# A change to a kernel

A Trainium2 kernel in raw Bass. Each change is traced through the code before it is run; then its result is given, and at the end why.

## The inputs

The reference program's inputs, by name, type and shape:

~~~text
L0_attn_x: float32 [16, 512, 256]
L0_attn_Wr: float32 [256, 256]
L0_attn_Wk: float32 [256, 256]
L0_attn_Wv: float32 [256, 256]
L0_attn_Wo: float32 [256, 256]
L0_attn_W1: float32 [1024, 256]
L0_attn_b1: float32 [1024]
L0_attn_W2: float32 [256, 1024]
L0_attn_b2: float32 [256]
L0_attn_ln1_g: float32 [256]
L0_attn_ln1_b: float32 [256]
L0_attn_ln2_g: float32 [256]
L0_attn_ln2_b: float32 [256]
L0_ffn_We: float32 [8, 256, 256]
L0_ffn_be: float32 [8, 256]
L0_ffn_Wg: float32 [256, 8]
L0_ffn_bg: float32 [8]
~~~

## The kernel

This version passes the check below. Parts that the changes do not touch are left out, as marked.

~~~python
from contextlib import ExitStack
import concourse.bass as bass
from concourse import mybir
F32 = mybir.dt.float32
F32R = mybir.dt.float32r
U32 = mybir.dt.uint32
ALU = mybir.AluOpType
ACT = mybir.ActivationFunctionType
P = 128
B, T, D, F, E = 16, 512, 256, 1024, 8
STEPS = 16
N = STEPS * B
CHUNKS = T // STEPS
TILES = N // P
DK = D // P
FK = F // P
RKV_TILES = 3 * DK
EPS = 1e-5
THRESHOLD = 2.0
# ... lines 20 to 22 left out
COLS = COL_H2 + DK * B
LAG_RKV = -1
LAG_Y = 1
LAG_S = 3
LAG_Z = 5
LAG_M = 6
LAG_F = 7
LIF_BEATS = CHUNKS + 4
FIRST_STEADY = LAG_F
UNROLL = 4
STEADY_TURNS = (CHUNKS - 1 + LAG_RKV + 1 - FIRST_STEADY) // UNROLL
FIRST_DRAIN = FIRST_STEADY + UNROLL * STEADY_TURNS
LAST_FULL = CHUNKS - 1 + LAG_Y
# ... lines 36 to 42 left out
C_BEXP = C_BE2 + D
C_ALL = C_BEXP + D
PIECE = DK * D
PIECE0 = DK * (D + E)
W1_PIECES = DK * F // PIECE
# ... lines 48 to 63 stand in the diff
    @property
    def edge(self):
        return self.turn is None and (self.k < FIRST_STEADY or self.k > LAST_FULL)
    def value(self, per, lag, add=0):
        n = per * (self.k - lag) + add
        return n if self.turn is None else self.turn * (UNROLL * per) + n
    def has(self, lag):
        return self.turn is not None or 0 <= self.k - lag < CHUNKS
    def lif(self):
        return self.turn is not None or 0 <= self.k < LIF_BEATS
    def chunk(self, lag):
        return self.value(1, lag)
    def slot(self, lag, slots):
        return (self.k - lag) % slots
    def fills(self, add=0):
        if self.turn is not None:
            return self.turn * (UNROLL * 8) + 8 * self.k - 4 + add
        done = lambda lag: min(max(self.k - lag, 0), CHUNKS)
        return 3 * done(LAG_RKV) + 4 * done(LAG_Y) + done(LAG_S) + add
    def loads(self, lag, slots):
        n = 16 * ((self.k - lag) // slots + 1)
        return n if self.turn is None else self.turn * (16 * UNROLL // slots) + n
def some(n):
    return not isinstance(n, int) or n > 0
def build(nc, x_T, x_tok, w_rkv, w_o, w_1, w_2, w_e0, w_e, consts, out):
    with ExitStack() as ctx:
        def sb(name, shape, dt=F32):
# ... lines 91 to 97 stand in the diff
        we0_hi, we0_lo = sb("we0_hi", [P, PIECE0], F32R), sb("we0_lo", [P, PIECE0], F32R)
        we_hi, we_lo = sb("we_hi", [P, E - 1, PIECE], F32R), sb("we_lo", [P, E - 1, PIECE], F32R)
        cst = sb("cst", [P, C_ALL])
# ... lines 101 to 112 stand in the diff
        y = sb("y", [P, DK * N])
        v_spikes = y[:].rearrange("p (t c) -> p t c", t=STEPS)
        x1n = sb("x1n", [P, TILES, D])
        x1 = sb("x1", [P, 4, DK, N])
        x1_hi, x1_lo = sb("x1_hi", [P, DK, N], F32R), sb("x1_lo", [P, DK, N], F32R)
        s1 = sb("s1", [P, FK, N], F32R)
        z = sb("z", [P, DK, N])
        xb = sb("xb", [P, TILES, D])
        w = sb("w", [P, TILES, D])
        x3 = sb("x3", [P, TILES, D])
# ... lines 123 to 126 left out
        res = sb("res", [P, TILES, D])
        logit = sb("logit", [P, TILES, E])
        top = sb("top", [P, TILES, 8])
        top_at = sb("top_at", [P, TILES, 8], U32)
        top_atf = sb("top_atf", [P, TILES, 2])
        gdiff, gexp = sb("gdiff", [P, TILES]), sb("gexp", [P, TILES])
# ... lines 133 to 149 stand in the diff
        xt_loaded = [sem("xt_loaded0"), sem("xt_loaded1")]
        xa_loaded, xb_loaded = sem("xa_loaded"), sem("xb_loaded")
        out_stored = sem("out_stored")
        vec_set, pool_set = sem("vec_set"), sem("pool_set")
        proj_filled, proj_read = sem("proj_filled"), sem("proj_read")
        lif = sem("lif")
        y_steps, attn_done, ln1_steps = sem("y_steps"), sem("attn_done"), sem("ln1_steps")
        x1T_done, x1_ready, x1_lo_ready = sem("x1T_done"), sem("x1_ready"), sem("x1_lo_ready")
        s1_ready = sem("s1_ready")
        z_ready, zT_done, xb_ready = sem("z_ready"), sem("zT_done"), sem("xb_ready")
        ln2_steps, ln3_steps = sem("ln2_steps"), sem("ln3_steps")
        x3T_done, x3_hi_ready, x3_lo_ready = sem("x3T_done"), sem("x3_hi_ready"), sem("x3_lo_ready")
        rstd_ready = [sem(f"rstd_ready{i}") for i in range(4)]
        e0_done, expert_done = sem("e0_done"), sem("expert_done")
# ... lines 164 to 172 stand in the diff
                return w_1[:, s], w1_hi[:, s], w1_lo[:, s], PIECE
            p -= W1_PIECES
# ... lines 175 to 184 left out
        def run_beats(eng, beat):
# ... lines 186 to 190 left out
            for k in range(FIRST_DRAIN, LAST_BEAT + 1):
                beat(Beat(k))
        block = ctx.enter_context(nc.Block())
# ... lines 194 to 210 stand in the diff
                        if some(p - RAW_SLOTS + 1):
                            sp.wait_ge(split_lo, p - RAW_SLOTS + 1)
                        sp.dma_start(term[:, p % RAW_SLOTS, 0:n], src).then_inc(raw_loaded[p % RAW_SLOTS], 16)
                if b.has(LAG_Y - 1):
                    if some(b.value(LN1_STEPS, LAG_Y, 1)):
                        sp.wait_ge(ln1_steps, b.value(LN1_STEPS, LAG_Y, 1))
                    sp.dma_start(xa[:], x_tok[b.chunk(LAG_Y - 1)]).then_inc(xa_loaded, 16)
                if b.has(LAG_Z - 1):
# ... lines 219 to 229 stand in the diff
                mm, n = None, 3 * len(parts)
                i = 0
                for a_hi, a_lo, b_hi, b_lo in parts:
                    for lhs, rhs in ((a_hi, b_hi), (a_lo, b_hi), (a_hi, b_lo)):
                        mm = pe.matmul(dst, lhs, rhs, start=(i == 0), stop=(i == n - 1))
                        i += 1
                return mm
            def proj_bank(b, fill):
                if some(b.fills(fill - 1)):
# ... lines 239 to 258 stand in the diff
                                       wo[:, k, :], start=(k == 0), stop=(k == DK - 1))
                mm.then_inc(attn_done, 1)
            def transpose4(dst, src_tile, done):
                for i in range(2):
                    for j in range(2):
                        mm = pe.transpose(dst[:, i, j * P:(j + 1) * P], src_tile(i, j), ident)
                mm.then_inc(done, 1)
            def w2(b, fill):
                bank = proj_bank(b, fill)
# ... lines 268 to 280 left out
                        def cols(k):
                            c = k * F + (2 * f + e) * P
                            return slice(c, c + P)
# ... lines 284 to 299 left out
            def expert(b, e):
                if some(b.value(E - 1, LAG_M, e - 2)):
                    pe.wait_ge(term_ready, b.value(E - 1, LAG_M, e - 2))
                bank = (b.slot(LAG_M, 2) * (E - 1) + e - 1) % 2
                for j in range(TILES):
                    mm = split_product(ps_e[:, bank, j, :],
                                       [(*x3_tile(b, LAG_M, k, j), we_hi[:, e - 1, k * D:(k + 1) * D],
                                         we_lo[:, e - 1, k * D:(k + 1) * D]) for k in range(DK)])
# ... lines 308 to 322 stand in the diff
                if b.has(LAG_F):
                    pe.wait_ge(fin_steps, b.value(FIN_STEPS, LAG_F, 1))
                transpose4(ps_zx, lambda j, k: z[:, k, j * P:(j + 1) * P], zT_done)
            def beat(b):
                edge = b.edge
                if b.has(LAG_Z) and edge:
# ... lines 329 to 338 stand in the diff
                if b.has(LAG_M) and edge:
                    if b.k == LAG_M:
                        pe.wait_ge(split_lo, PIECES)
# ... lines 342 to 348 stand in the diff
                        pe.wait_ge(split_lo, W1_PIECES + W2_PIECES)
                    w2(b, fill)
                    fill += 1
                if b.has(LAG_Y):
                    pe.wait_ge(ln1_steps, b.value(LN1_STEPS, LAG_Y, LN1_STEPS))
                    transpose4(ps_attn, lambda k, j: x1n[:, j, k * P:(k + 1) * P], x1T_done)
                if b.has(LAG_M):
# ... lines 356 to 373 stand in the diff
            def copy(out_, in_):
                return nc.scalar.activation(out_, in_, ACT.Identity)
# ... lines 376 to 382 stand in the diff
                    copy(v, ps_proj[:, bank, 0:tiles, :].rearrange("p g (t b) -> p g t b", b=B)).then_inc(proj_read, 1)
                    return
                for e in range(tiles):
                    last = nc.scalar.activation(dst[:, :, col + e * B:col + (e + 1) * B],
                                                ps_proj[:, bank, e, :].rearrange("p (t b) -> p t b", b=B),
                                                ACT.Identity, bias=cst[:, bias + e:bias + e + 1])
                last.then_inc(proj_read, 1)
            def read_x1(b):
# ... lines 391 to 396 left out
                for k in range(DK):
                    nc.scalar.activation(x1[:, slot, k, :], ps_attn[:, k, :], ACT.Identity,
                                         bias=cst[:, C_BE1 + k:C_BE1 + k + 1],
                                         scale=cst[:, C_G1 + k:C_G1 + k + 1]).then_inc(x1_ready, 1)
                act.wait_ge(x1_ready, b.value(3, LAG_Y, 2))
                copy(x1_hi[:], x1[:, slot]).then_inc(x1_ready, 1)
            def read_expert(b, e):
                slot = (e - 1) % RAW_SLOTS
                act.wait_ge(expert_done, b.value(E - 1, LAG_M, e))
                if e <= 3:
                    if some(b.value(SUM_STEPS, LAG_F, 1)):
                        act.wait_ge(sum_steps, b.value(SUM_STEPS, LAG_F, e + 3))
# ... lines 409 to 434 stand in the diff
                    read_x1(b)
                if b.has(LAG_M):
# ... lines 437 to 465 stand in the diff
            def spikes_view(slot, tile, tiles):
# ... lines 467 to 481 stand in the diff
            def plain(b):
                if b.turn is not None:
                    dve.sem_inc(dve_waited, 1)
            def z_sum(b, k):
# ... lines 486 to 526 left out
            def bn_aggr(b, ln, steps, per, lag, done):
                after(steps, per, lag, b, done)
                plain(b)
                for j in range(TILES):
                    v.bn_aggr(mv[ln][:, j, :], stats[ln][:, j, :]).then_inc(steps, 1)
            def normalise(b, ln, dst, src, steps, lag):
                dve.wait_ge(rstd_ready[ln], b.value(2, lag, 2))
# ... lines 534 to 539 stand in the diff
                if some(b.value(1, LAG_Y)):
# ... lines 541 to 546 stand in the diff
                v.scalar_tensor_tensor(out=w[:, j, :], in0=w[:, j, :], scalar=rstd[1][:, j:j + 1],
                                       in1=xb[:, j, :], op0=ALU.mult, op1=ALU.add).then_inc(ln2_steps, 1)
            def x3_low(b):
# ... lines 550 to 555 left out
            def gate_stage(b, step):
# ... lines 557 to 588 left out
                if step in (7, 8):
                    chain(10)
                    if step == 7:
                        if some(b.value(E - 1, LAG_M + 2, E - 1)):
                            dve.wait_ge(term_ready, b.value(E - 1, LAG_M + 2, E - 1))
                        if some(b.value(1, LAG_M + 2, 1)):
                            dve.wait_ge(gateT_done, b.value(1, LAG_M + 2, 1))
                    dst, at, weight = ((gate[:, gslot], 0, g1st), (gate_b[:], 1, g2nd))[step - 7]
                    for j in range(TILES):
                        v.tensor_scalar(dst[:, j, :], cst[:, C_IOTA:C_IOTA + E], top_atf[:, j, at:at + 1],
                                        weight[:, j:j + 1], ALU.is_equal, ALU.mult).then_inc(gate_steps, 1)
# ... lines 600 to 608 stand in the diff
                                       scalar=gate[:, b.slot(LAG_M, 2), j, 0:1], in1=x3[:, j, :],
                                       op0=ALU.mult, op1=ALU.add).then_inc(e0_added, 1)
            def fin_stage(b, step):
                chain = lambda n: after(fin_steps, FIN_STEPS, LAG_F, b, n)
                if step == 0:
                    dve.wait_ge(bias_done, b.value(1, LAG_F, 1))
                    dve.wait_ge(e0_added, b.value(2, LAG_F, 2))
                    v.tensor_tensor(acc[:], acc[:], ps_zx[:], ALU.add).then_inc(fin_steps, 1)
                if step == 1:
                    dve.wait_ge(sum_steps, b.value(SUM_STEPS, LAG_F, SUM_STEPS))
                    for j in range(TILES):
                        bn_stats(3, j, res[:, j, :], fin_steps)
# ... lines 621 to 627 stand in the diff
                    if slot == at["z_sum"]:
                        z_sum(b, 0)
                        z_sum(b, 1)
                if b.has(LAG_Y):
# ... lines 632 to 638 stand in the diff
                if b.has(LAG_Z):
                    for j in range(TILES):
# ... lines 641 to 646 left out
                if b.has(LAG_Y):
# ... lines 648 to 654 left out
                    if slot == at["ln1_aggr"]:
                        bn_aggr(b, 0, ln1_steps, LN1_STEPS, LAG_Y, 3)
# ... lines 657 to 663 stand in the diff
                    for j in range(TILES):
                        if slot == at["ln2_scale"][j]:
# ... lines 666 to 678 left out
                    if slot == at["ln3_aggr"]:
                        bn_aggr(b, 2, ln3_steps, LN3_STEPS, LAG_Z, 2)
                if b.has(LAG_M):
# ... lines 682 to 693 stand in the diff
                    if slot == at["fin_aggr"]:
# ... lines 695 to 701 stand in the diff
                    return 0, COLS
                has = [0 <= b.k - lag < CHUNKS for lag in (0, 2, 4)]
                edges = [0, COL_H1, COL_H2, COLS]
                return edges[has.index(True)], edges[3 - has[::-1].index(True)]
# ... lines 706 to 712 stand in the diff
            def beat(b):
                if 0 < b.k <= LIF_BEATS:
                    dve.wait_ge(lif, b.value(2 * STEPS, 0))
                side(b, -1)
                if b.lif():
# ... lines 718 to 725 stand in the diff
                        lif_reset(b, t, c0, c1)
                        side(b, 2 * t + 1)
# ... lines 728 to 740 stand in the diff
            g = nc.gpsimd
            def plain(b):
# ... lines 743 to 750 left out
            def spikes_h1(b, part):
                if part == 0:
                    if some(b.value(2 * STEPS, 0)):
                        pool.wait_ge(lif, b.value(2 * STEPS, 0))
                    if some(b.fills()):
                        pool.wait_ge(proj_filled, b.fills())
                    plain(b)
                for e in range(2):
                    ft = 2 * part + e
                    last = g.tensor_scalar(s1[:, ft, :].rearrange("p (t b) -> p t b", b=B),
# ... lines 761 to 766 stand in the diff
                    if some(b.value(SUM_STEPS, lag)):
                        pool.wait_ge(sum_steps, b.value(SUM_STEPS, lag))
                    first = term[:, 0, 0:PIECE]
                else:
                    pool.wait_ge(sum_steps, b.value(SUM_STEPS, lag, e - 2))
                    first = psum_terms[:].rearrange("p j d -> p (j d)")
                g.tensor_tensor(psum_terms[:].rearrange("p j d -> p (j d)"), first,
                                term[:, (e - 1) % RAW_SLOTS, 0:PIECE], ALU.add).then_inc(sum_steps, 1)
            def add_all(b):
                pool.wait_ge(sum_steps, b.value(SUM_STEPS, LAG_F, SUM_STEPS - 1))
                pool.wait_ge(fin_steps, b.value(FIN_STEPS, LAG_F, 1))
# ... lines 778 to 818 stand in the diff
                        _, hi, lo, n = pieces_of(p)
                        pool.wait_ge(split_hi, p + 1)
                        g.tensor_tensor(lo, term[:, p % RAW_SLOTS, 0:n], hi.bitcast(F32),
# ... lines 822 to 828 stand in the diff
    import concourse.bacc as bacc
    from concourse.bass_utils import run_bass_kernel_spmd
    a = {k: np.asarray(v) for k, v in inputs.items()}
    x = a["L0_attn_x"]
    by_time = x.transpose(1, 0, 2).reshape(CHUNKS, N, D)
# ... lines 834 to 842 stand in the diff
        wide(np.arange(E, dtype=np.float32)), np.eye(P, dtype=np.float32),
        wide(a["L0_attn_ln2_g"]), wide(a["L0_attn_ln2_b"]), bias_rows], axis=1)
# ... lines 845 to 851 stand in the diff
        "w_e0": k_first(np.concatenate([we[0], a["L0_ffn_Wg"]], axis=1)).reshape(P, PIECE0),
        "w_e": np.stack([k_first(we[e]).reshape(P, PIECE) for e in range(1, E)]),
# ... lines 854 to 865 left out
~~~

## The check

Each version is built for the chip and then run in the instruction-level simulator with its race detector on. The run must end, and the outputs must be finite and agree with the reference within bounds. A version can fail by a data race, a semaphore race, a deadlock, NaN or inf, wrong values, a read of memory that it has not written, or a refusal by the build. The simulator fills memory that was never written with NaN and refuses most reads of bytes that still belong to an earlier tile. The race detector takes semaphore waits and drains, with what follows from them, as order. Queue order serves between TensorE's matmuls and transposes, except in the row-tile case below; on another engine it does not order a compute instruction's write after an earlier compute instruction's read, whatever the distance. It also counts as data races, when nothing orders them, two engines on one PSUM bank and 32-partition quadrant, reads included; two matmuls from different row tiles of one tiling mode into one bank and quadrant; and two Pool instructions in which different Q7 cores both read or both write the same 16 partitions, the cores being counted from each operand's start partition. A wait on an engine's compute instruction covers its earlier compute instructions. Most reads of SBUF or PSUM bytes last written under another tensor's name are refused, padding included.

## Change 1, to the kernel above

~~~diff
--- before.py
+++ after.py
@@ -48,16 +48,21 @@
 W2_PIECES = FK * D // PIECE
 PIECES = W1_PIECES + W2_PIECES + E
 RAW_SLOTS = 4
-STEADY = dict(z_sum=0, y=(1, 2, 3, 4, 5), fin_sum=6, gate=(7, 8, 9, 10, 15, 16, 17, 19, 20, 21),
-              ln1_sum=11, ln1_stats=(12, 13), ln1_aggr=14, ln1_norm=18,
-              ln2_stats=(15, 16), ln2_aggr=17, ln2_scale=(22, 23), ln2_add=24,
-              ln3_stats=25, ln3_aggr=26, add_e0=(26, 27), ln3_norm=28,
-              fin_stats=29, fin_aggr=30, x3_low=31, fin_norm=31)
-EDGE = dict(z_sum=-1, y=(-1,) * 5, fin_sum=0, gate=(4, 5, 6, 7, 10, 11, 12, 14, 15, 16),
+ROW_HH, ROW_LH, ROW_HL = 0, 32, 64
+STACK = ROW_HL + E
+DVE_SPIKES = 2
+STEADY = dict(y=(0, 1, 2, 3, 4), z_sum=5, spikes_h1=6, fin_sum=15,
+              gate=(6, 8, 9, 10, 12, 13, 14, 15, 16, 17, 18, 20), add_e0=(18, 22),
+              ln1_sum=7, ln1_stats=(8, 9), ln1_aggr=10, ln1_norm=14,
+              ln2_stats=(11, 12), ln2_aggr=13, ln2_scale=(16, 17), ln2_add=19,
+              ln3_stats=20, ln3_aggr=21, ln3_shift=24, x3_low=30,
+              fin_stats=25, fin_aggr=26, fin_shift=28)
+EDGE = dict(z_sum=-1, y=(-1,) * 5, spikes_h1=-1, fin_sum=0,
+            gate=(4, 5, 6, 7, 10, 11, 12, 14, 15, 16, 17, 18), add_e0=(19, 20),
             ln1_sum=4, ln1_stats=(5, 6), ln1_aggr=7, ln1_norm=12,
             ln2_stats=(0, 1), ln2_aggr=2, ln2_scale=(8, 9), ln2_add=13,
-            ln3_stats=17, ln3_aggr=18, add_e0=(19, 20), ln3_norm=24,
-            fin_stats=25, fin_aggr=26, x3_low=31, fin_norm=31)
+            ln3_stats=17, ln3_aggr=18, ln3_shift=24, x3_low=31,
+            fin_stats=25, fin_aggr=26, fin_shift=31)
 class Beat:
     def __init__(self, k, turn=None):
         self.k, self.turn = k, turn
@@ -91,7 +96,8 @@
             return ctx.enter_context(nc.sbuf_tensor(name, shape, dt))
         def sem(name):
             return ctx.enter_context(nc.semaphore(name))
-        wrkv = sb("wrkv", [P, DK, RKV_TILES * P])
+        wrkv_raw = sb("wrkv_raw", [P, 3, DK * D])
+        wrkv_hi, wrkv_lo = sb("wrkv_hi", [P, 3, DK * D], F32R), sb("wrkv_lo", [P, 3, DK * D], F32R)
         wo = sb("wo", [P, DK, D])
         w1_hi, w1_lo = sb("w1_hi", [P, DK * F], F32R), sb("w1_lo", [P, DK * F], F32R)
         w2_hi, w2_lo = sb("w2_hi", [P, FK * D], F32R), sb("w2_lo", [P, FK * D], F32R)
@@ -101,12 +107,14 @@
         ident = cst[:, C_ID:C_ID + P]
         ln2_gain = cst[:, C_G2:C_G2 + D]
         ln2_bias = cst[:, C_BE2:C_BE2 + D]
-        expert_bias = cst[0:E, C_BEXP:C_BEXP + D]
+        bias_raw = cst[0:STACK, C_BEXP:C_BEXP + D]
+        bias_stack = sb("bias_stack", [STACK, D], F32R)
         decay = sb("decay", [P, DK * B, STEPS])
         neg_half = sb("neg_half", [P, TILES])
-        X = sb("X", [P, 2, STEPS, COLS])
         U = sb("U", [P, 2, STEPS, COLS])
+        V = sb("V", [P, COLS])
         xt = sb("xt", [P, 2, DK, N])
+        x_hi, x_lo = sb("x_hi", [P, DK, N], F32R), sb("x_lo", [P, DK, N], F32R)
         xa = sb("xa", [P, TILES, D])
         h = sb("h", [P, DK * B, STEPS])
         h_last = sb("h_last", [P, DK * B])
@@ -133,17 +141,23 @@
         gden, g1st, g2nd = sb("gden", [P, TILES]), sb("g1st", [P, TILES]), sb("g2nd", [P, TILES])
         gate_b = sb("gate_b", [P, TILES, E])
         gate = sb("gate", [P, 2, TILES, E])
-        gate_T = sb("gate_T", [E, TILES, P])
+        gate_parts = sb("gate_parts", [P, TILES, STACK], F32R)
+        gate_T = sb("gate_T", [STACK, TILES, P], F32R)
         stats = [sb(f"stats{i}", [P, TILES, 6]) for i in range(4)]
         mv = [sb(f"mv{i}", [P, TILES, 2]) for i in range(4)]
         veps = [sb(f"veps{i}", [P, TILES]) for i in range(4)]
+        shift = [sb(f"shift{i}", [P, TILES]) for i in range(4)]
         rstd = [sb(f"rstd{i}", [P, TILES]) for i in range(4)]
         ps_proj = ctx.enter_context(nc.psum_tensor("ps_proj", [P, 2, 2, N], F32))
         ps_attn = ctx.enter_context(nc.psum_tensor("ps_attn", [P, 2, 256], F32))
         ps_zx = ctx.enter_context(nc.psum_tensor("ps_zx", [P, 2, 256], F32))
         ps_e0 = ctx.enter_context(nc.psum_tensor("ps_e0", [P, TILES, 512], F32))
         ps_e = ctx.enter_context(nc.psum_tensor("ps_e", [P, 2, TILES, D], F32))
-        fixed_loaded = sem("fixed_loaded")
+        consts_loaded = sem("consts_loaded")
+        wrkv_loaded = [sem(f"wrkv_loaded{f}") for f in range(3)]
+        wrkv_hi_ready, wrkv_lo_ready = sem("wrkv_hi_ready"), sem("wrkv_lo_ready")
+        x_hi_ready, x_lo_ready = sem("x_hi_ready"), sem("x_lo_ready")
+        bias_hi_ready, bias_lo_ready = sem("bias_hi_ready"), sem("bias_lo_ready")
         wo_loaded = sem("wo_loaded")
         raw_loaded = [sem(f"raw_loaded{i}") for i in range(RAW_SLOTS)]
         split_hi, split_lo = sem("split_hi"), sem("split_lo")
@@ -164,9 +178,10 @@
         gate_steps, gexp_ready = sem("gate_steps"), sem("gexp_ready")
         gateT_done, gateT_ready, bias_done = sem("gateT_done"), sem("gateT_ready"), sem("bias_done")
         e0_added, term_ready, sum_steps = sem("e0_added"), sem("term_ready"), sem("sum_steps")
-        fin_steps = sem("fin_steps")
+        fin_steps, x3_ready, res_ready = sem("fin_steps"), sem("x3_ready"), sem("res_ready")
         dve_waited, pool_waited = sem("dve_waited"), sem("pool_waited")
-        Y_STEPS, LN1_STEPS, LN2_STEPS, LN3_STEPS, GATE_STEPS, FIN_STEPS, SUM_STEPS = 7, 7, 8, 6, 15, 7, 7
+        Y_STEPS, LN1_STEPS, LN2_STEPS, LN3_STEPS, GATE_STEPS, FIN_STEPS, SUM_STEPS = 7, 7, 8, 5, 17, 6, 7
+        GATES_DONE = 15
         def pieces_of(p):
             if p < W1_PIECES:
                 s = slice(p * PIECE, (p + 1) * PIECE)
@@ -194,17 +209,18 @@
         @block.sync
         def _(sp):
             def load_xt(b):
-                if b.turn is not None or b.k - LAG_RKV >= 2:
-                    if some(Beat(b.k - 1, b.turn).fills()):
-                        sp.wait_ge(proj_filled, Beat(b.k - 1, b.turn).fills())
+                if some(b.value(1, LAG_RKV + 1)):
+                    sp.wait_ge(x_lo_ready, b.value(1, LAG_RKV + 1))
                 s = b.slot(LAG_RKV, 2)
                 sp.dma_start(xt[:, s], x_T[b.chunk(LAG_RKV)]).then_inc(xt_loaded[s], 16)
-            sp.dma_start(wrkv[:], w_rkv).then_inc(fixed_loaded, 16)
-            sp.dma_start(cst[:], consts).then_inc(fixed_loaded, 16)
-            sp.dma_start(wo[:], w_o).then_inc(wo_loaded, 16)
+            for f in range(3):
+                sp.dma_start(wrkv_raw[:, f, :], w_rkv[f]).then_inc(wrkv_loaded[f], 16)
             def beat(b):
                 if b.has(LAG_RKV):
                     load_xt(b)
+                if b.turn is None and b.k == LAG_RKV:
+                    sp.dma_start(cst[:], consts).then_inc(consts_loaded, 16)
+                    sp.dma_start(wo[:], w_o).then_inc(wo_loaded, 16)
                 if b.turn is None:
                     for p in pieces_in(b.k):
                         src, _, _, n = pieces_of(p)
@@ -219,11 +235,7 @@
                     if some(b.value(LN2_STEPS, LAG_Z, LN2_STEPS)):
                         sp.wait_ge(ln2_steps, b.value(LN2_STEPS, LAG_Z, LN2_STEPS))
                     sp.dma_start(xb[:], x_tok[b.chunk(LAG_Z - 1)]).then_inc(xb_loaded, 16)
-                if b.has(LAG_F):
-                    sp.wait_ge(fin_steps, b.value(FIN_STEPS, LAG_F, FIN_STEPS))
-                    sp.dma_start(out[b.chunk(LAG_F)], res[:]).then_inc(out_stored, 16)
             run_beats(sp, beat)
-            sp.wait_ge(out_stored, 16 * CHUNKS)
         @block.tensor
         def _(pe):
             def split_product(dst, parts, k0=True, last_k=True):
@@ -239,20 +251,26 @@
                     pe.wait_ge(proj_read, b.fills(fill - 1))
                 base = b.fills() if b.turn is None else 0
                 return (base + fill) % 2
-            def rkv(b):
-                pe.wait_ge(xt_loaded[b.slot(LAG_RKV, 2)], b.loads(LAG_RKV, 2))
-                for f in range(3):
-                    bank = proj_bank(b, f)
-                    for e in range(2):
-                        for k in range(DK):
-                            c = (2 * f + e) * P
-                            mm = pe.matmul(ps_proj[:, bank, e, :], wrkv[:, k, c:c + P],
-                                           xt[:, b.slot(LAG_RKV, 2), k, :], start=(k == 0), stop=(k == DK - 1))
-                    mm.then_inc(proj_filled, 1)
+            def rkv(b, f):
+                if f == 0:
+                    pe.wait_ge(x_lo_ready, b.value(1, LAG_RKV, 1))
+                if b.turn is None and b.k == LAG_RKV:
+                    pe.wait_ge(wrkv_lo_ready, f + 1)
+                bank = proj_bank(b, f)
+                for e in range(2):
+                    def cols(k):
+                        c = k * D + e * P
+                        return slice(c, c + P)
+                    mm = split_product(ps_proj[:, bank, e, :],
+                                       [(wrkv_hi[:, f, cols(k)], wrkv_lo[:, f, cols(k)], x_hi[:, k, :], x_lo[:, k, :])
+                                        for k in range(DK)])
+                mm.then_inc(proj_filled, 1)
             def attn(b):
                 pe.wait_ge(y_steps, b.value(Y_STEPS, LAG_Y, Y_STEPS))
                 if some(b.value(3, LAG_Y)):
                     pe.wait_ge(x1_ready, b.value(3, LAG_Y))
+                if some(b.value(1, LAG_M)):
+                    pe.wait_ge(gateT_ready, b.value(1, LAG_M))
                 for j in range(TILES):
                     for k in range(DK):
                         mm = pe.matmul(ps_attn[:, j, :], y[:, k * N + j * P:k * N + (j + 1) * P],
@@ -308,15 +326,17 @@
                 mm.then_inc(expert_done, 1)
             def gates_T(b):
                 pe.wait_ge(gate_steps, b.value(GATE_STEPS, LAG_M, GATE_STEPS))
-                if b.has(LAG_Z):
-                    pe.wait_ge(x3_lo_ready, b.value(1, LAG_Z, 1))
                 for j in range(TILES):
-                    mm = pe.transpose(ps_zx[0:E, j, 0:P], gate[:, b.slot(LAG_M, 2), j, :], ident)
+                    mm = pe.transpose(ps_attn[0:STACK, j, 0:P], gate_parts[:, j, :].bitcast(F32), ident)
                 mm.then_inc(gateT_done, 1)
             def biases(b):
                 pe.wait_ge(gateT_ready, b.value(1, LAG_M, 1))
+                if b.has(LAG_Z):
+                    pe.wait_ge(x3_lo_ready, b.value(1, LAG_Z, 1))
+                if b.turn is None and b.k == LAG_M:
+                    pe.wait_ge(bias_lo_ready, 1)
                 for j in range(TILES):
-                    mm = pe.matmul(ps_zx[:, j, :], gate_T[:, j, :], expert_bias, start=True, stop=True)
+                    mm = pe.matmul(ps_zx[:, j, :], gate_T[:, j, :], bias_stack[:], start=True, stop=True)
                 mm.then_inc(bias_done, 1)
             def z_T(b):
                 pe.wait_ge(z_ready, b.value(2, LAG_Z, 2))
@@ -329,10 +349,11 @@
                     z_T(b)
                 if b.has(LAG_M) and not edge:
                     expert0(b)
+                if b.has(LAG_RKV) and not edge:
+                    rkv(b, 0)
                 if b.has(LAG_Y):
                     if b.turn is None and b.k == LAG_Y:
                         pe.wait_ge(wo_loaded, 16)
-                        pe.wait_ge(split_lo, W1_PIECES)
                     attn(b)
                 if b.has(LAG_Z) and not edge:
                     z_T(b)
@@ -342,7 +363,9 @@
                     expert0(b)
                 fill = 0
                 if b.has(LAG_RKV):
-                    rkv(b)
+                    for f in range(3):
+                        if f or edge:
+                            rkv(b, f)
                     fill += 3
                 if b.has(LAG_S):
                     if b.turn is None and b.k == LAG_S:
@@ -356,18 +379,20 @@
                     expert(b, 1)
                     expert(b, 2)
                 if b.has(LAG_Y):
+                    if b.turn is None and b.k == LAG_Y:
+                        pe.wait_ge(split_lo, W1_PIECES)
                     w1(b, fill)
+                if b.has(LAG_M):
+                    expert(b, 3)
                 if b.has(LAG_Z):
-                    pe.wait_ge(ln3_steps, b.value(LN3_STEPS, LAG_Z, LN3_STEPS))
+                    pe.wait_ge(x3_ready, b.value(1, LAG_Z, 1))
                     transpose4(ps_zx, lambda k, j: x3[:, j, k * P:(k + 1) * P], x3T_done)
                 if b.has(LAG_M):
-                    expert(b, 3)
                     gates_T(b)
-                    expert(b, 4)
+                    for e in range(4, E):
+                        expert(b, e)
                     biases(b)
-                    for e in range(5, E):
-                        expert(b, e)
-            pe.wait_ge(fixed_loaded, 32)
+            pe.wait_ge(consts_loaded, 16)
             run_beats(pe, beat)
         @block.scalar
         def _(act):
@@ -376,7 +401,7 @@
             def to_lif(b, fill, col, tiles, bias):
                 base = b.fills() if b.turn is None else 0
                 bank = (base + fill) % 2
-                dst = X[:, (b.k + 1) % 2, :, :]
+                dst = U[:, (b.k + 1) % 2, :, :]
                 act.wait_ge(proj_filled, b.fills(fill + 1))
                 if bias is None:
                     v = dst[:, :, col:col + tiles * B].rearrange("p t (g b) -> p g t b", b=B)
@@ -409,26 +434,40 @@
                 else:
                     act.wait_ge(sum_steps, b.value(SUM_STEPS, LAG_M, max(e - 5, 1)))
                 if e == 1:
-                    act.wait_ge(gate_steps, b.value(GATE_STEPS, LAG_M, GATE_STEPS))
+                    act.wait_ge(gate_steps, b.value(GATE_STEPS, LAG_M, GATES_DONE))
                 bank = (b.slot(LAG_M, 2) * (E - 1) + e - 1) % 2
                 for j in range(TILES):
                     last = nc.scalar.activation(term[:, slot, j * D:(j + 1) * D], ps_e[:, bank, j, :],
                                                 ACT.Identity, scale=gate[:, b.slot(LAG_M, 2), j, e:e + 1])
                 last.then_inc(term_ready, 1)
+            def split_x(b):
+                act.wait_ge(xt_loaded[b.slot(LAG_RKV, 2)], b.loads(LAG_RKV, 2))
+                if some(b.fills()):
+                    act.wait_ge(proj_filled, b.fills())
+                copy(x_hi[:], xt[:, b.slot(LAG_RKV, 2)]).then_inc(x_hi_ready, 1)
+            def normalised(ln, dst, src):
+                for j in range(TILES):
+                    last = nc.scalar.activation(dst[:, j, :], src[:, j, :], ACT.Identity,
+                                                bias=shift[ln][:, j:j + 1], scale=rstd[ln][:, j:j + 1])
+                return last
             def beat(b):
                 if b.turn is None and b.k == LAG_M:
                     act.wait_ge(split_lo, PIECES)
+                if b.has(LAG_RKV):
+                    split_x(b)
+                fill = 0
+                if b.has(LAG_RKV):
+                    if b.has(LAG_Y):
+                        act.wait_ge(y_steps, b.value(Y_STEPS, LAG_Y, Y_STEPS))
+                    for f in range(3):
+                        to_lif(b, f, 2 * f * B, 2, None)
+                    fill += 3
                 if b.has(LAG_M):
                     act.wait_ge(gate_steps, b.value(GATE_STEPS, LAG_M, 7))
                     nc.scalar.activation(gexp[:], gdiff[:], ACT.Exp).then_inc(gexp_ready, 1)
-                if 0 <= b.k <= LIF_BEATS:
-                    act.wait_ge(lif, b.value(2 * STEPS, 0, 1 if b.lif() else 0))
-                fill = 0
-                if b.has(LAG_RKV):
-                    for f in range(3):
-                        to_lif(b, f, 2 * f * B, 2, None)
-                    fill += 3
                 if b.has(LAG_S):
+                    if b.has(LAG_Z):
+                        act.wait_ge(z_ready, b.value(2, LAG_Z, 2))
                     to_lif(b, fill, COL_H2, 2, C_B2)
                     fill += 1
                 if b.has(LAG_Y):
@@ -437,29 +476,49 @@
                     read_expert(b, 1)
                     read_expert(b, 2)
                 if b.has(LAG_Y):
+                    if b.has(LAG_S):
+                        act.wait_ge(s1_ready, b.value(FK, LAG_S, FK))
                     for f in range(4):
                         to_lif(b, fill + f, COL_H1 + 2 * f * B, 2, C_B1 + 2 * f)
+                if b.has(LAG_Z):
+                    act.wait_ge(ln3_steps, b.value(LN3_STEPS, LAG_Z, LN3_STEPS))
+                    if b.has(LAG_M):
+                        act.wait_ge(e0_added, b.value(2, LAG_M, 2))
+                    if some(b.value(1, LAG_Z)):
+                        act.wait_ge(x3T_done, b.value(1, LAG_Z))
+                    normalised(2, x3, w).then_inc(x3_ready, 1)
+                if b.has(LAG_M):
+                    read_expert(b, 3)
                 if b.has(LAG_Z):
                     act.wait_ge(x3T_done, b.value(1, LAG_Z, 1))
                     if some(b.value(E - 1, LAG_Z + 2, E - 1)):
                         act.wait_ge(expert_done, b.value(E - 1, LAG_Z + 2, E - 1))
                     copy(x3_hi[:, b.slot(LAG_Z, 2)], ps_zx[:]).then_inc(x3_hi_ready, 1)
                 if b.has(LAG_M):
-                    read_expert(b, 3)
                     act.wait_ge(gateT_done, b.value(1, LAG_M, 1))
                     if some(b.value(1, LAG_M)):
                         act.wait_ge(bias_done, b.value(1, LAG_M))
-                    copy(gate_T[:], ps_zx[0:E, :, 0:P]).then_inc(gateT_ready, 1)
+                    copy(gate_T[:], ps_attn[0:STACK, :, 0:P]).then_inc(gateT_ready, 1)
                     for e in range(4, E):
                         read_expert(b, e)
+                if b.has(LAG_F):
+                    act.wait_ge(fin_steps, b.value(FIN_STEPS, LAG_F, FIN_STEPS))
+                    normalised(3, res, res).then_inc(res_ready, 1)
+                    act.wait_ge(res_ready, b.value(1, LAG_F, 1))
+                    act.dma_start(out[b.chunk(LAG_F)], res[:]).then_inc(out_stored, 16)
                 if b.turn is None:
                     for p in pieces_in(b.k):
                         _, hi, _, n = pieces_of(p)
                         act.wait_ge(raw_loaded[p % RAW_SLOTS], 16 * (p // RAW_SLOTS + 1))
                         copy(hi, term[:, p % RAW_SLOTS, 0:n]).then_inc(split_hi, 1)
-            act.wait_ge(fixed_loaded, 32)
-            act.wait_ge(vec_set, 4)
+            for f in range(3):
+                act.wait_ge(wrkv_loaded[f], 16)
+                copy(wrkv_hi[:, f, :], wrkv_raw[:, f, :]).then_inc(wrkv_hi_ready, 1)
+            act.wait_ge(consts_loaded, 16)
+            copy(bias_stack[:], bias_raw).then_inc(bias_hi_ready, 1)
+            act.wait_ge(vec_set, 5)
             run_beats(act, beat)
+            act.wait_ge(out_stored, 16 * CHUNKS)
         @block.vector
         def _(dve):
             v = nc.vector
@@ -467,15 +526,14 @@
                 return U[:, slot, :, tile * B:(tile + tiles) * B]
             def lif_membrane(b, t, c0, c1):
                 s = b.k % 2
-                before = X[:, s, t - 1, c0:c1] if t else X[:, 1 - s, STEPS - 1, c0:c1]
                 dve.wait_ge(lif, b.value(2 * STEPS, 0, 2 * t))
-                v.scalar_tensor_tensor(out=U[:, s, t, c0:c1], in0=before, scalar=0.5, in1=X[:, s, t, c0:c1],
+                v.scalar_tensor_tensor(out=U[:, s, t, c0:c1], in0=V[:, c0:c1], scalar=0.5, in1=U[:, s, t, c0:c1],
                                        op0=ALU.mult, op1=ALU.add).then_inc(lif, 1)
             def lif_reset(b, t, c0, c1):
                 s = b.k % 2
                 u = U[:, s, t, c0:c1]
                 dve.wait_ge(lif, b.value(2 * STEPS, 0, 2 * t + 1))
-                v.scalar_tensor_tensor(out=X[:, s, t, c0:c1], in0=u, scalar=THRESHOLD, in1=u,
+                v.scalar_tensor_tensor(out=V[:, c0:c1], in0=u, scalar=THRESHOLD, in1=u,
                                        op0=ALU.is_lt, op1=ALU.mult).then_inc(lif, 1)
             def after(sem_, per, lag, b, n):
                 dve.wait_ge(sem_, b.value(per, lag, n))
@@ -534,6 +592,10 @@
                 for j in range(TILES):
                     v.tensor_scalar(dst[:, j, :], src[:, j, :], mv[ln][:, j, 0:1], rstd[ln][:, j:j + 1],
                                     ALU.subtract, ALU.mult).then_inc(steps, 1)
+            def mean_shift(b, ln, steps, lag):
+                dve.wait_ge(rstd_ready[ln], b.value(2, lag, 2))
+                v.scalar_tensor_tensor(out=shift[ln][:], in0=mv[ln][:, :, 0], scalar=-1.0, in1=rstd[ln][:],
+                                       op0=ALU.mult, op1=ALU.mult).then_inc(steps, 1)
             def ln1_sum(b):
                 dve.wait_ge(attn_done, b.value(1, LAG_Y, 1))
                 dve.wait_ge(xa_loaded, b.value(16, LAG_Y, 16))
@@ -541,6 +603,8 @@
                     dve.wait_ge(x1T_done, b.value(1, LAG_Y))
                 v.tensor_tensor(x1n[:], xa[:], ps_attn[:], ALU.add).then_inc(ln1_steps, 1)
             def ln2_scale(b, j):
+                if j == 0 and some(b.value(1, LAG_Z)):
+                    dve.wait_ge(x3_ready, b.value(1, LAG_Z))
                 v.scalar_tensor_tensor(out=w[:, j, :], in0=ps_zx[:, j, :], scalar=mv[1][:, j, 0:1],
                                        in1=ln2_gain, op0=ALU.subtract, op1=ALU.mult).then_inc(ln2_steps, 1)
             def ln2_add(b, j):
@@ -600,9 +664,20 @@
                 if step == 9:
                     chain(14)
                     v.tensor_tensor(gate[:, gslot], gate[:, gslot], gate_b[:], ALU.add).then_inc(gate_steps, 1)
+                if step == 10:
+                    chain(GATES_DONE)
+                    if some(b.value(1, LAG_M)):
+                        dve.wait_ge(gateT_done, b.value(1, LAG_M))
+                    for row in (ROW_HH, ROW_HL):
+                        last = v.tensor_copy(gate_parts[:, :, row:row + E], gate[:, gslot])
+                    last.then_inc(gate_steps, 1)
+                if step == 11:
+                    chain(GATES_DONE + 1)
+                    v.tensor_tensor(gate_parts[:, :, ROW_LH:ROW_LH + E], gate[:, gslot],
+                                    gate_parts[:, :, 0:E].bitcast(F32), ALU.subtract).then_inc(gate_steps, 1)
             def add_e0(b, j):
                 if j == 0:
-                    dve.wait_ge(gate_steps, b.value(GATE_STEPS, LAG_M, GATE_STEPS))
+                    dve.wait_ge(gate_steps, b.value(GATE_STEPS, LAG_M, GATES_DONE))
                     if some(b.value(SUM_STEPS, LAG_M)):
                         dve.wait_ge(sum_steps, b.value(SUM_STEPS, LAG_M))
                 v.scalar_tensor_tensor(out=acc[:, j, :], in0=ps_e0[:, j, 0:D],
@@ -621,7 +696,7 @@
                 if step == 2:
                     bn_aggr(b, 3, fin_steps, FIN_STEPS, LAG_F, 3)
                 if step == 3:
-                    normalise(b, 3, res, res, fin_steps, LAG_F)
+                    mean_shift(b, 3, fin_steps, LAG_F)
             def side(b, slot):
                 at = EDGE if b.edge else STEADY
                 if b.has(LAG_Z):
@@ -632,7 +707,7 @@
                     for step in range(5):
                         if slot == at["y"][step]:
                             y_stage(b, step)
-                if b.edge and b.has(LAG_S) and slot == -1:
+                if b.has(LAG_S) and slot == at["spikes_h1"]:
                     spikes_h1(b)
                 if b.has(LAG_F) and slot == at["fin_sum"]:
                     fin_stage(b, 0)
@@ -657,7 +732,7 @@
                     if slot == at["ln1_norm"]:
                         normalise(b, 0, x1n, x1n, ln1_steps, LAG_Y)
                 if b.has(LAG_M):
-                    for step in range(10):
+                    for step in range(12):
                         if slot == at["gate"][step]:
                             gate_stage(b, step)
                 if b.has(LAG_Z):
@@ -682,12 +757,8 @@
                     for j in range(TILES):
                         if slot == at["add_e0"][j]:
                             add_e0(b, j)
-                if b.has(LAG_Z) and slot == at["ln3_norm"]:
-                    if b.has(LAG_M):
-                        dve.wait_ge(e0_added, b.value(2, LAG_M, 2))
-                    if some(b.value(1, LAG_Z)):
-                        dve.wait_ge(x3T_done, b.value(1, LAG_Z))
-                    normalise(b, 2, x3, w, ln3_steps, LAG_Z)
+                if b.has(LAG_Z) and slot == at["ln3_shift"]:
+                    mean_shift(b, 2, ln3_steps, LAG_Z)
                 if b.has(LAG_F):
                     if slot == at["fin_stats"]:
                         fin_stage(b, 1)
@@ -695,7 +766,7 @@
                         fin_stage(b, 2)
                 if b.has(LAG_Z) and slot == at["x3_low"]:
                     x3_low(b)
-                if b.has(LAG_F) and slot == at["fin_norm"]:
+                if b.has(LAG_F) and slot == at["fin_shift"]:
                     fin_stage(b, 3)
             def lif_columns(b):
                 if b.turn is not None:
@@ -706,7 +777,7 @@
             def spikes_h1(b):
                 if some(b.fills()):
                     dve.wait_ge(proj_filled, b.fills())
-                for ft in range(FK):
+                for ft in range(0 if b.edge else FK - DVE_SPIKES, FK):
                     v.tensor_scalar(s1[:, ft, :].rearrange("p (t b) -> p t b", b=B),
                                     U[:, (b.k - 1) % 2, :, COL_H1 + ft * B:COL_H1 + (ft + 1) * B],
                                     THRESHOLD, None, ALU.is_ge).then_inc(s1_ready, 1)
@@ -718,8 +789,6 @@
                     c0, c1 = lif_columns(b)
                     if some(b.fills()):
                         dve.wait_ge(proj_read, b.fills())
-                    if b.turn is not None or FIRST_DRAIN <= b.k <= LAST_FULL + 1:
-                        dve.wait_ge(s1_ready, b.value(FK, LAG_S))
                     for t in range(STEPS):
                         lif_membrane(b, t, c0, c1)
                         side(b, 2 * t)
@@ -728,13 +797,21 @@
                 else:
                     for slot in range(2 * STEPS):
                         side(b, slot)
-            v.memset(X[:, 1, STEPS - 1, :], 0.0).then_inc(vec_set, 1)
+            v.memset(V[:], 0.0).then_inc(vec_set, 1)
             v.memset(h_last[:], 0.0).then_inc(vec_set, 1)
             v.memset(decay[:], DECAY).then_inc(vec_set, 1)
-            dve.wait_ge(vec_set, 3)
+            v.memset(gate_parts[:].bitcast(F32), 0.0).then_inc(vec_set, 1)
+            dve.wait_ge(vec_set, 4)
             v.memset(decay[:, :, 0], 0.0).then_inc(vec_set, 1)
-            dve.wait_ge(vec_set, 4)
-            dve.wait_ge(fixed_loaded, 32)
+            for f in range(3):
+                dve.wait_ge(wrkv_hi_ready, f + 1)
+                v.tensor_tensor(wrkv_lo[:, f, :], wrkv_raw[:, f, :], wrkv_hi[:, f, :].bitcast(F32),
+                                ALU.subtract).then_inc(wrkv_lo_ready, 1)
+            dve.wait_ge(vec_set, 5)
+            dve.wait_ge(bias_hi_ready, 1)
+            rows = slice(ROW_HL, STACK)
+            v.tensor_tensor(bias_stack[rows, :], bias_raw[rows, :], bias_stack[rows, :].bitcast(F32),
+                            ALU.subtract).then_inc(bias_lo_ready, 1)
             run_beats(dve, beat)
         @block.gpsimd
         def _(pool):
@@ -761,6 +838,10 @@
                                            U[:, (b.k - 1) % 2, :, COL_H1 + ft * B:COL_H1 + (ft + 1) * B],
                                            THRESHOLD, None, ALU.is_ge)
                 last.then_inc(s1_ready, 2)
+            def split_x(b):
+                pool.wait_ge(x_hi_ready, b.value(1, LAG_RKV, 1))
+                g.tensor_tensor(x_lo[:], xt[:, b.slot(LAG_RKV, 2)], x_hi[:].bitcast(F32),
+                                ALU.subtract).then_inc(x_lo_ready, 1)
             def add_term(b, lag, e):
                 pool.wait_ge(term_ready, b.value(E - 1, lag, e))
                 if e == 2:
@@ -778,41 +859,55 @@
                 if some(b.value(16, LAG_F)):
                     pool.wait_ge(out_stored, b.value(16, LAG_F))
                 g.tensor_tensor(res[:], acc[:], psum_terms[:], ALU.add).then_inc(sum_steps, 1)
+            def add_bias(b):
+                pool.wait_ge(xb_loaded, b.value(16, LAG_Z, 16))
+                for j in range(TILES):
+                    last = g.tensor_tensor(xb[:, j, :], xb[:, j, :], ln2_bias, ALU.add)
+                last.then_inc(xb_ready, 1)
+            def split_x1(b):
+                pool.wait_ge(x1_ready, b.value(3, LAG_Y, 3))
+                g.tensor_tensor(x1_lo[:], x1[:, b.slot(LAG_Y, 4)], x1_hi[:].bitcast(F32),
+                                ALU.subtract).then_inc(x1_lo_ready, 1)
             def beat(b):
-                if b.has(LAG_Z):
-                    pool.wait_ge(xb_loaded, b.value(16, LAG_Z, 16))
-                    for j in range(TILES):
-                        last = g.tensor_tensor(xb[:, j, :], xb[:, j, :], ln2_bias, ALU.add)
-                    last.then_inc(xb_ready, 1)
-                if not b.edge:
-                    for part in range(4):
+                has_y, has_z, has_m, has_f = (b.has(lag) for lag in (LAG_Y, LAG_Z, LAG_M, LAG_F))
+                if b.has(LAG_RKV):
+                    split_x(b)
+                if b.edge:
+                    if has_z:
+                        add_bias(b)
+                    if has_f:
+                        add_term(b, LAG_F, 4)
+                else:
+                    for part in range((FK - DVE_SPIKES) // 2):
                         spikes_h1(b, part)
-                        add_term(b, LAG_F, 4 + part)
-                    add_all(b)
-                elif b.has(LAG_F):
-                    add_term(b, LAG_F, 4)
-                if b.has(LAG_Y):
+                    if has_f:
+                        add_term(b, LAG_F, 4)
+                        add_term(b, LAG_F, 5)
+                if has_y:
                     reciprocal_std(b, 0, ln1_steps, LN1_STEPS, LAG_Y, 5)
-                if b.has(LAG_Z):
+                if has_z:
                     reciprocal_std(b, 1, ln2_steps, LN2_STEPS, LAG_Z, 4)
-                if b.has(LAG_Y):
-                    pool.wait_ge(x1_ready, b.value(3, LAG_Y, 3))
-                    g.tensor_tensor(x1_lo[:], x1[:, b.slot(LAG_Y, 4)], x1_hi[:].bitcast(F32),
-                                    ALU.subtract).then_inc(x1_lo_ready, 1)
-                if b.edge and b.has(LAG_F):
-                    add_term(b, LAG_F, 5)
+                if b.edge:
+                    if has_y:
+                        split_x1(b)
+                    if has_f:
+                        for e in (5, 6, 7):
+                            add_term(b, LAG_F, e)
+                        add_all(b)
+                else:
                     add_term(b, LAG_F, 6)
+                    split_x1(b)
+                    add_bias(b)
                     add_term(b, LAG_F, 7)
                     add_all(b)
-                if b.has(LAG_M) and not b.edge:
                     add_term(b, LAG_M, 2)
-                if b.has(LAG_Z):
+                if has_z:
                     reciprocal_std(b, 2, ln3_steps, LN3_STEPS, LAG_Z, 4)
-                if b.has(LAG_F):
+                if has_f:
                     reciprocal_std(b, 3, fin_steps, FIN_STEPS, LAG_F, 5)
-                if b.has(LAG_M) and b.edge:
-                    add_term(b, LAG_M, 2)
-                if b.has(LAG_M):
+                if has_m:
+                    if b.edge:
+                        add_term(b, LAG_M, 2)
                     add_term(b, LAG_M, 3)
                 if b.turn is None:
                     for p in pieces_in(b.k):
@@ -822,7 +917,7 @@
                                         ALU.subtract).then_inc(split_lo, 1)
             g.memset(neg_half[:], -0.5).then_inc(pool_set, 1)
             pool.wait_ge(pool_set, 1)
-            pool.wait_ge(fixed_loaded, 32)
+            pool.wait_ge(consts_loaded, 16)
             run_beats(pool, beat)
 def kernel(**inputs):
     import numpy as np
@@ -834,9 +929,10 @@
     col = lambda v, n: v.reshape(n, P).T
     wide = lambda v: np.broadcast_to(v.reshape(1, -1), (P, v.size))
     k_first = lambda m: m.reshape(m.shape[0] // P, P, m.shape[1]).transpose(1, 0, 2)
-    w_qkv = np.concatenate([a["L0_attn_Wr"], a["L0_attn_Wk"], a["L0_attn_Wv"]], axis=0)
     we = a["L0_ffn_We"]
-    bias_rows = np.concatenate([a["L0_ffn_be"], np.zeros((P - E, D), np.float32)], axis=0)
+    bias_rows = np.zeros((P, D), np.float32)
+    for row in (ROW_HH, ROW_LH, ROW_HL):
+        bias_rows[row:row + E] = a["L0_ffn_be"]
     consts = np.concatenate([
         col(a["L0_attn_b1"], FK), col(a["L0_attn_b2"], DK), col(a["L0_attn_ln1_g"], DK),
         col(a["L0_attn_ln1_b"], DK), wide(a["L0_ffn_bg"]), wide(a["L0_ffn_bg"]),
@@ -845,7 +941,7 @@
     arrays = {
         "x_T": by_time.transpose(0, 2, 1).reshape(CHUNKS, DK, P, N).transpose(0, 2, 1, 3),
         "x_tok": by_time.reshape(CHUNKS, TILES, P, D).transpose(0, 2, 1, 3),
-        "w_rkv": k_first(w_qkv.T),
+        "w_rkv": np.stack([k_first(a[f"L0_attn_W{m}"].T).reshape(P, DK * D) for m in "rkv"]),
         "w_o": k_first(a["L0_attn_Wo"].T),
         "w_1": k_first(a["L0_attn_W1"].T).reshape(P, DK * F),
         "w_2": k_first(a["L0_attn_W2"].T).reshape(P, FK * D),
~~~

### Trace

1. Hunks in order.
- Slot tables: STEADY renumbered; `fin_sum` goes from 6 to 15 in STEADY, `ln2_stats` from (15, 16) to (11, 12), `z_sum` from 0 to 5; gate grows to 12 steps; `spikes_h1` gets a slot.
- Buffers: `X` goes and `V` (one copy) comes; `wrkv` becomes raw, hi and lo; `x_hi`, `x_lo`, `bias_stack`, `gate_parts`, a 72-row `gate_T` and `shift` are added.
- Semaphores: split-ready counters, `x3_ready`, `res_ready`; FIN_STEPS 6, LN3_STEPS 5, GATE_STEPS 17.
- SP: loads reordered; the output store moves to ACT.
- PE: split rkv, fill 0 pulled ahead in steady beats; gate transpose into `ps_attn`; biases moved to the end.
- ACT: `split_x`, rkv reads moved before `gexp`, normalisations of x3 and res added.
- DVE: LIF in place in `U`, `mean_shift`, two gate steps, `spikes_h1` for two tiles.
- Pool: `split_x`, three spike parts, reordered adds.
- Host: bias rows replicated at 0, 32 and 64; `w_rkv` stacked.

2. Slot ranges. CHUNKS is 512/16 = 32, so STEADY_TURNS = (32 - 1 - 1 + 1 - 7)//4 = 6. Beats 7 to 30 run as 6 turns of 4, and `edge` is False whenever `turn` is set. STEADY is therefore really used, first at beat 7, where chunk lags Y, S, Z, M and F are all present.

3. U in place. ACT writes `U[:, (b.k + 1) % 2]` in beat k, the slot that beat k-1 left for its readers. Do those reads finish first? For rkv columns, ACT waits `y_steps` at Y_STEPS; at k=0 no LIF has used slot 1; at k=1 chunk 0 is in LAG_Y and the wait exists. For H2, LAG_Z starts at k=5; at k=3 and k=4 the earlier LIF covered only columns below COL_H2, since lag 4 begins at k=4. For H1, `s1_ready` at FK is waited from k=3, and beats 0 and 1 covered only lag 0. The removed `lif` wait is replaced too: DVE waits `lif` at the beat's start, before y and z work. The buffer holds.

4. V. Membrane reads `V[:, c0:c1]` after `lif` 2t, reset writes it after 2t+1. `v.memset(V[:], 0.0)` is covered by `dve.wait_ge(vec_set, 4)`. Columns that first join later still hold that zero. Nothing wrong here.

5. Bias stack. `bias_stack` is copied whole, 72 rows, by ACT; DVE then subtracts on rows 64 to 71, all operands starting at partition 64, so quadrants match. `gate_parts` is zeroed in full, so columns 8 to 31 and 40 to 63 are written before the transpose. Stack terms are hi·hi, lo·hi and hi·lo. PE waits `bias_lo_ready` at k=6. Legal and ordered.

6. Gate transpose in `ps_attn`. Could it overwrite x1 while ACT still reads it? x1T precedes it on PE, and `w1` sits between them; the head of w1 is left out, so its x1 wait is not seen. The next attn waits `gateT_ready`, which orders ACT's copy before the overwrite. This place is not pressed further.

7. The steady move of `fin_sum`. Who waits for it? PE's `z_T` has
`if b.has(LAG_F): pe.wait_ge(fin_steps, b.value(FIN_STEPS, LAG_F, 1))`
before `transpose4(ps_zx, ...)`. At beat 7 the value is 6·0 + 1 = 1, and in the next beat 6·1 + 1 = 7: this beat's own first fin step, not an earlier one. That step is `fin_stage(b, 0)`, which adds `ps_zx` into `acc` and is issued by DVE at slot 15. Is z_T's result needed by DVE before slot 15?

8. DVE's list in beat 7: slots 0 to 4 y, 5 z_sum, 6 spikes and gate 0, 7 ln1_sum, 8 and 9 ln1_stats, 11 and 12 `ln2_stats`, 13 `ln2_aggr`, 15 `fin_sum`, 16 and 17 `ln2_scale`. The printed ln2_scale computes `ps_zx[:, j, :]` minus `mv[1][:, j, 0:1]`, and mv[1] comes from stats[1]. So the statistics are per token over the z that z_T puts into `ps_zx`: z itself lies feature-first in SBUF and has no other token-major copy. The body of ln2_stats is in left-out lines; for correct statistics it has to follow `zT_done`. In the former table fin_sum at 6 preceded ln2_stats at 15, and EDGE still issues fin_sum in slot 0 ahead of ln2_stats in the same slot, as the order in `side` shows. STEADY alone reverses them.

9. The cycle at beat 7: DVE at slot 11 needs `zT_done`; PE's z_T needs `fin_steps` ≥ 1; DVE increments `fin_steps` only at slot 15, behind slot 11 on the same queue. VectorE's queue is strict FIFO by the Trainium skill's TensorE page, so slot 15 cannot pass slot 11. If ln2_stats did not wait, it would instead read a bank still holding the bias sums, which would be stale values; the passing code's form makes the wait the sensible reading.

10. A second route, as a test. On PE in steady beats z_T stands before rkv 1 and 2, which come from `for f in range(3): if f or edge: rkv(b, f)`. With z_T blocked, `proj_filled` stops after fill 0. ACT's loop of `to_lif` waits for fills 1 and 2, and `gexp` comes only after that loop. The gate steps that turn `gexp` into `g1st` and `g2nd` are issued before step 7 at slot 15, some of them at slots 12 to 14; within slot 15, `fin_sum` precedes gate step 7. So DVE also needs `gexp_ready` before slot 15, although that wait again is in left-out lines. Both routes close on the same missing increment.

11. Could anything else supply the increment? `fin_steps` is raised only by fin_stage steps on DVE, six per beat: sum, two stats, two aggr, one shift. At the start of beat 7 none has run, since LAG_F is first met there. The edge beats before have no chunk at LAG_F, so they do not show the trouble.

12. Remaining places, briefly. Output: ACT waits `res_ready` before the DMA, and Pool's `add_all` waits `out_stored`, so `res` is not overwritten early. x3: `ln2_scale` waits `x3_ready` before w is rewritten, and ACT waits `x3T_done` before x3 is. `xt`: SP waits `x_lo_ready`, and x_lo follows x_hi. `x_hi` is rewritten only after `proj_filled` at b.fills(). Space falls by X's 32 KiB, against about 12 KiB for the weight split plus smaller buffers.

13. Weighing. Edge beats up to 6 show no fault in the printed lines. At beat 7, PE waits for DVE's slot 15 while DVE waits for PE at slot 11. That is met on every schedule. A stop with no progress is forecast; a stale read with wrong values is the lesser alternative if the hidden waits differ.

Verdict before the run: it deadlocks (chance of passing: 4 in 100).

### Result

The version deadlocked.

~~~text
DeadlockException: Deadlock detected!
simulate(): machine quiescent with 15 timeline(s) still parked — deadlock:
  Core 0: PE waits for DVE, DVE waits for PE.
  The program has branches, so an instruction said to be still to come may never run.
  Core 0: PE is stuck at I-1285 (Matmult, kernel.py:282): fin_steps (Sem156) is 0 and must be >= 1. DVE I-5780 (TensorTensor, kernel.py:691) would add 1, but comes 23 instructions after I-5735, where DVE is stuck; 71 more instructions would add to it.
  Core 0: DVE is stuck at I-5735 (BNStats, kernel.py:584): zT_done (Sem135) is 2 and must be >= 3. PE I-1288 (Matmult, kernel.py:282) would add 1, but comes 3 instructions after I-1285, where PE is stuck; 9 more instructions would add to it.
  Core 0: ACT is stuck at I-3906 (Activation, kernel.py:400): proj_filled (Sem124) i
~~~

## Trying a fix

Step 9 of the trace found this cycle: PE's wait for `fin_steps` (0, needs 1) and DVE's for `zT_done` (2, needs 3) are its two sides. STEADY must issue `fin_sum` before `ln2_stats`; slot 6, the former place, does. ACT's line is cut.

~~~diff
--- before.py
+++ after.py
@@ -52,5 +52,5 @@
 STACK = ROW_HL + E
 DVE_SPIKES = 2
-STEADY = dict(y=(0, 1, 2, 3, 4), z_sum=5, spikes_h1=6, fin_sum=15,
+STEADY = dict(y=(0, 1, 2, 3, 4), z_sum=5, spikes_h1=6, fin_sum=6,
               gate=(6, 8, 9, 10, 12, 13, 14, 15, 16, 17, 18, 20), add_e0=(18, 22),
               ln1_sum=7, ln1_stats=(8, 9), ln1_aggr=10, ln1_norm=14,
~~~

At slot 6 `fin_sum` needs only `bias_done` and `e0_added` of the previous beat, both reachable without this beat's `z_T`. Then `z_T`, rkv fills 1 and 2 and `gexp` can proceed before DVE's slots 11 and 12. Counts and space stay the same. The later chain through `add_all` to `add_e0` at slot 18 closes in the printed lines. The risk is a race or wait in left-out lines that the stop at beat 7 hid. Chance of passing: 77 in 100.

The patched version passed the check.

The patched version passed, which confirms that the order of `fin_sum` against `ln2_stats` in STEADY was the fault; it was not run on a chip. The patch cures the cycle and adds no wait. It gives up only the later place that the change gave to `fin_sum`; every other hunk stays, though no run tested one alone. EDGE needs no mending. The forecast's "both reachable without this beat's `z_T`" holds in the printed lines.

## Why change 1 failed

The rule that decides, from the code and the message, is that an increment must not be queued behind a wait that needs it. Before the change, `fin_sum=6` stood ahead of `ln2_stats=(15, 16)` in STEADY, so the wait in `z_T` was met in time. By the Trainium skill's TensorE page VectorE's queue is strict FIFO, so a chip would hang too (not run).

The trace in hindsight. The forecast was right, by the real cause: steps 7 to 9 found the reversed order, and step 9 closed the cycle at beat 7. Step 8 rested on the left-out body of `ln2_stats`; the message settles it, since BNStats waits on `zT_done`. That also rules out the stale read of steps 9 and 13 as the first failure. Step 10's second route rested on left-out gate lines; the message shows ACT stuck on `proj_filled`, as that step expected, but does not confirm the `gexp_ready` wait. Step 6 left the unseen x1 wait in `w1` open; the patched version's pass shows only that the check raised nothing there.

To carry over. When a slot table that orders one engine's work is renumbered, check for each semaphore another engine waits on that its increment still comes before every wait on this engine that needs that other engine's later work.
